# A change to a kernel

A Trainium2 kernel in raw Bass. Each change is traced through the code before it is run; then its result is given, and at the end why.

## The inputs

The reference program's inputs, by name, type and shape:

~~~text
x: float32 [128, 128, 128]
adj: float32 [128, 128, 128]
nodemask: float32 [128, 128]
L0_gnn_W1: float32 [5, 128, 256]
L0_gnn_b1: float32 [5, 256]
L0_gnn_W2: float32 [5, 256, 128]
L0_gnn_b2: float32 [5, 128]
L0_gnn_fusion_w: float32 [5]
L1_gnn_Wq: float32 [128, 128]
L1_gnn_Wk: float32 [128, 128]
L1_gnn_Wv: float32 [128, 128]
L1_gnn_Wo: float32 [128, 128]
L1_gnn_bo: float32 [128]
L2_gnn_W: float32 [128, 128]
L2_gnn_b: float32 [128]
L3_gnn_weight: float32 [5, 128, 128]
L3_gnn_w_ih: float32 [384, 128]
L3_gnn_w_hh: float32 [384, 128]
L3_gnn_b_ih: float32 [384]
L3_gnn_b_hh: float32 [384]
~~~

## The kernel

This version passes the check below. Parts that the changes do not touch are left out, as marked.

~~~python
from contextlib import ExitStack
import concourse.bass as bass
from concourse import mybir
F32 = mybir.dt.float32
ALU = mybir.AluOpType
ACT = mybir.ActivationFunctionType
AX_X = mybir.AxisListType.X
P = 128
GB = 4
NG = 2
W = GB * P
HEADS, DH = 8, 16
NN, NS = 25, 32
GROUPS = [list(range(25)), [0, 1, 2, 3, 4, 5, 6, 7, 8], [0, 9, 10, 11, 12, 13, 14],
          [6, 7, 8, 12, 13, 14], [3, 4, 5, 9, 10, 11]]
NK = len(GROUPS)
LAYERS = 5
LN_EPS, ADJ_EPS = 1e-5, 1e-6
SCALE = float(DH) ** -0.5
PER = dict(
    l0_prep=10 * NG, l0_pow=NG, y_mm=NG, y_t=NG, w1_mm=2 * NG, hid_t=2 * NG, z_mm=2 * NG, z_lo=NG, z_hi=NG,
    o_mm=NG, o_relu=NG, fused=2 * NG, fused_mm=NG, y1=NG,
    ln1=3 * NG, ln1_pow=NG, ln2=3 * NG, ln2_pow=NG, ln3=3 * NG, ln3_pow=NG, x1=NG, x2=NG,
    adjt_mm=NG, adj_t=NG, adj_te=NG, x1t_mm=NG, x1_t=NG, x1_b=NG, k_mm=NG, q_mm=NG, v_mm=NG, k_t=NG, q_t=NG, v_p=NG,
    s_mm=GB * NG, s_max=GB * NG, s_neg=GB * NG, e_act=2 * GB * NG, et_mm=2 * GB * NG, p_t=2 * GB * NG,
    av_mm=GB * NG, o_t=2 * NG, u_mm=2 * NG, den=2 * NG, o_n=2 * NG, ont_mm=2 * NG, on_t=2 * NG, wo_mm=2 * NG, y2=2 * NG,
    deg=3 * NG, deg_pow=NG, dinv=NG, x2t_mm=NG, x2_t=NG, t_mm=NG, t_b=NG, t_d=NG, a_mm=NG, a_relu=NG, y3=NG,
)
PER_GRU = dict(
    a_bin=1, x3=1, x3t_mm=1, h_first=1, h_mm=LAYERS - 1, h_tok=LAYERS - 1,
    agg_mm=LAYERS, agg_t=LAYERS, r_mm=LAYERS, hn_mm=LAYERS, in_mm=LAYERS, zg_mm=LAYERS,
    r_act=LAYERS, u_act=LAYERS, n_act=LAYERS, z_act=LAYERS, rv=LAYERS, rw=LAYERS, hd=LAYERS, he=LAYERS, h_new=LAYERS,
    f_mm=1, y4=1, ln4=3, ln4_pow=1, x4=1,
)
LAG = 3
def attention_steps(half):
    at = (1, half)
    out = [(*at, "x1", 0, 2), (*at, "x1_t", 0, 2), (*at, "qkv", 0, 7)]
    for b in range(GB):
        out += [(*at, "s", b, 4), (*at, "t", b, 3)]
        if b == 2:
            out += [(*at, "on", 0, 2), (*at, "wo", 0, 1)]
        out += [(*at, "a", b, 1)]
        if b == 1:
            out += [(*at, "u", 0, 1)]
    return out + [(*at, "u", 1, 2), (*at, "on", 1, 2), (*at, "wo", 1, 2)]
def first_third_steps(half):
    end, last, start = (1 - half, 1 - half), (2 - half, 1 - half), (0, half)
    return [(*end, "l0_z", 0, 2), (*end, "l0_z", 1, 2), (*end, "l0_out", 0, 2),
            (*last, "x2", 0, 1), (*last, "x2_t", 0, 2), (*last, "l2_t", 0, 4), (*last, "l2_agg", 0, 3),
            (*end, "adj_t", 0, 2), (*end, "l0_add", 0, 3),
            (*start, "l0_prep", 0, 4), (*start, "l0_y", 0, 2), (*start, "l0_hid", 0, 3), (*start, "l0_hid", 1, 3)]
def gated_steps(half):
    this, other, new = (2, half), (3 - half, 1 - half), (2 - half, 1 - half)
    slots = [(*this, 0), (*other, 3), (*this, 1), (*other, 4), (*this, 2)]
    out = []
    for n, (lag, g, layer) in enumerate(slots):
        def step(kind, t):
            return lag, g, kind, layer, t
        if n == 0:
            out += [step("agg", 2)]
        out += [step("r", 2), step("hn", 1)]
        if n + 1 < len(slots):
            nxt = slots[n + 1]
            out += [(*nxt[:2], "turn", nxt[2], 1), step("in", 1), (*nxt[:2], "agg", nxt[2], 1), step("z", 2)]
        else:
            out += [step("in", 1), (*other, "end", 0, 1), (*new, "bin", 0, 0), (*new, "x3", 0, 0), step("z", 2),
                    (*new, "begin", 0, 1), (*other, "out", 0, 0)]
    return out
def body_steps():
    out = []
    for half in range(NG):
        timed = []
        for n, (thread, steps) in enumerate((("A", attention_steps(half)), ("B", first_third_steps(half)), ("R", gated_steps(half)))):
            total, at = sum(s[-1] for s in steps), 0
            for s in steps:
                timed.append((at / total, n, len(timed), thread, s[:-1]))
                at += s[-1]
        out += [(thread, *s) for _, _, _, thread, s in sorted(timed)]
    return out
BODY = body_steps()
SLOTS = [(g, k) for thread, _, g, kind, k in BODY if kind == "agg"]
BEFORE = {slot: SLOTS[n - 1] for n, slot in enumerate(SLOTS)}
LAG_OF = {(g, k): lag for thread, lag, g, kind, k in BODY if kind == "agg"}
def gnn_stack_kernel(nc, x, adj, nodemask, W1, b1, W2, b2, fusion_w, Wq, Wk, Wv, Wo, bo, L2W, L2b,
                     Wl, w_ih, w_hh, b_ih, b_hh, out):
    NB = x.shape[0]
    ITERS = NB // (GB * NG)
    with ExitStack() as ctx:
        def sb(name, shape, dt=F32):
            return ctx.enter_context(nc.sbuf_tensor(name, shape, dt))
        def sem(name):
            return ctx.enter_context(nc.semaphore(name))
        S = {name: sem(name) for name in PER}
        SG = {name: [sem(f"{name}_g{g}") for g in range(NG)] for name in PER_GRU}
        consts_ready, w_in, w_prep, w_mm, w_evac = (sem(n) for n in ("consts_ready", "w_in", "w_prep", "w_mm", "w_evac"))
        wait_over = sem("wait_over")
        w_exp, w_pool = sem("w_exp"), sem("w_pool")
        x_in = [sem(f"x_in{g}") for g in range(NG)]
        small_in = [sem(f"small_in{g}") for g in range(NG)]
        adj_in = [sem(f"adj_in{g}") for g in range(NG)]
        adjr_in = [sem(f"adjr_in{g}") for g in range(NG)]
        km_in = [sem(f"km_in{g}") for g in range(NG)]
        out_done = [sem(f"out_done{g}") for g in range(NG)]
        def wait(eng, name, it, k):
            eng.wait_ge(S[name], it * PER[name] + k)
        def wait_g(eng, name, g, it, k):
            eng.wait_ge(SG[name][g], it * PER_GRU[name] + k)
        def passed(eng):
            eng.sem_inc(wait_over, 1)
        def program(eng, steps):
            def iteration(it, some):
                for thread, lag, g, kind, k in BODY:
                    if not some or 0 <= it - lag < ITERS:
                        steps(it - lag, g, kind, k)
            for it in range(LAG):
                iteration(it, True)
            with eng.Fori(LAG, ITERS) as it:
                iteration(it, False)
            for it in range(ITERS, ITERS + LAG):
                iteration(it, True)
        ident = sb("ident", [P, P])
        ident_small = sb("ident_small", [P, NS])
        member = sb("member", [P, NK, NS])
        member_p = sb("member_p", [P, NK])
        member_x = sb("member_x", [P, NK, NS])
        half_neg = sb("half_neg", [P, NK])
# ... lines 128 to 172 left out
        rs = [[sb(f"rs_{g}{j}", [P, GB]) for j in range(3)] for g in range(NG)]
        x1 = [sb("x1", [P, GB, P])] * NG
        x1b = [sb("x1b", [P, GB, P])] * NG
        x2 = [sb("x2", [P, GB, P])] * NG
        y2 = [sb(f"y2_{g}", [P, GB, P]) for g in range(NG)]
        y3 = [sb(f"y3_{g}", [P, GB, P]) for g in range(NG)]
        adjT = [sb(f"adjT_{g}", [P, GB, P]) for g in range(NG)]
# ... lines 180 to 202 left out
        x3 = [sb(f"x3_{g}", [P, GB, P]) for g in range(NG)]
# ... lines 204 to 206 left out
        agg = [sb(f"agg_{g}", [P, W]) for g in range(NG)]
# ... lines 208 to 218 left out
        def bank(name):
            return ctx.enter_context(nc.psum_tensor(name, [P, 512], F32))
        S0, S1, M0, M1, M2, RT, RA, RB = (bank(n) for n in ("S0", "S1", "M0", "M1", "M2", "RT", "RA", "RB"))
        def cols(t):
            return t[:, :, :].rearrange("p b d -> p (b d)")
        def per_graph(v):
            return v.unsqueeze(2).broadcast_to([P, GB, P])
# ... lines 226 to 228 left out
        WEIGHT_DMAS = 5 + 1 + 1 + 1 + 1 + 1 + 2 + 4 + 2 + 1
        block = ctx.enter_context(nc.Block())
        @block.sync
        def _(sp):
# ... lines 233 to 249 left out
            def load_small(g, it, again):
                b0 = it * (NG * GB) + g * GB
                for b in range(GB):
                    if again and b == 0:
                        wait(sp, "y_mm", it - 1, g + 1)
                    sp.dma_start(adjc[g][NS * b:NS * b + NS, :], adj[bass.ds(b0 + b, 1), 0:NS, 0:NS].rearrange("a n d -> (a n) d"))\
                        .then_inc(small_in[g], 16)
                    sp.dma_start(xs[g][NS * b:NS * b + NS, :], x[bass.ds(b0 + b, 1), 0:NS, :].rearrange("a n d -> (a n) d"))\
                        .then_inc(small_in[g], 16)
            def load(g, it, again):
                b0 = it * (NG * GB) + g * GB
                if g:
                    wait(sp, "adj_t", it, g)
                    wait(sp, "deg", it, 3 * g)
                elif again:
                    wait(sp, "adj_t", it - 1, NG)
                    wait(sp, "deg", it - 1, 3 * NG)
                sp.dma_start(adjn[g][:, :, :], ar[:, bass.ds(b0, GB), :]).then_inc(adj_in[g], 16)
                if again:
                    wait(sp, "x1", it - 1, g + 1)
                sp.dma_start(xin[g][:, :, :], xr[:, bass.ds(b0, GB), :]).then_inc(x_in[g], 16)
            def load_again(g, it, again):
                b0 = it * (NG * GB) + g * GB
                if again:
                    wait_g(sp, "a_bin", g, it - 1, 1)
                sp.dma_start(adjr[g][:, :, :], ar[:, bass.ds(b0, GB), :]).then_inc(adjr_in[g], 16)
            def spread_keys(g, it):
                wait(sp, "k_t", it, g + 1)
                for h in range(HEADS):
                    r = slice(DH * h, DH * h + DH)
                    sp.dma_start(km[g][r, :, h, :], kT[g][r, :, :]).then_inc(km_in[g], 16)
            def store(g, it):
                b0 = it * (NG * GB) + g * GB
                wait_g(sp, "x4", g, it, 1)
                sp.dma_start(outr[:, bass.ds(b0, GB), :], x4[g][:, :, :]).then_inc(out_done[g], 16)
            ORDER = [(0, 0, "small"), (1, 0, "keys"), (3, 0, "store"), (2, 1, "again"), (0, 0, "load"),
                     (0, 1, "small"), (1, 1, "keys"), (3, 1, "store"), (1, 0, "again"), (0, 1, "load")]
            def iteration(it, some):
                for lag, g, what in ORDER:
                    if some and not 0 <= it - lag < ITERS:
                        continue
                    n = it - lag
                    again = not (some and n == 0)
                    if what == "keys":
                        spread_keys(g, n)
# ... lines 295 to 298 left out
                    elif what == "again":
                        load_again(g, n, again)
                    else:
                        store(g, n)
            for g in range(NG):
# ... lines 304 to 313 left out
        def _(pool):
            n = [0]
            def after(ins):
                n[0] += 1
                ins.then_inc(w_pool, 1)
                pool.wait_ge(w_pool, n[0])
            after(pool.memset(stage[:, BIAS, :], 0.0))
            after(pool.memset(ident[:, :], 0.0))
            after(pool.affine_select(out=ident[:, :], in_=ident[:, :], compare_op=ALU.not_equal, fill=1.0,
                                     base=0, pattern=[[-1, P]], channel_multiplier=1))
            after(pool.memset(member[:, :, :], 0.0))
            for c, nodes in enumerate(GROUPS):
                a = 0
                while a < len(nodes):
                    b = a
                    while b + 1 < len(nodes) and nodes[b + 1] == nodes[b] + 1:
                        b += 1
                    pool.memset(member[:, c, nodes[a]:nodes[b] + 1], 1.0)
                    a = b + 1
            for t in (nat, hid_t, vp[0], km[0], km[1]):
                after(pool.memset(t[tuple([slice(None)] * len(t.shape))], 0.0))
            pool.memset(vp[0][:, :, :, DH:DH + 1], 1.0)
            pool.memset(half_neg[:, :], -0.5).then_inc(consts_ready, 1)
            def root(v, r):
                return pool.tensor_tensor(r[:, :], v[:, :], half_neg[:, 0:GB], ALU.pow)
            def steps(it, g, kind, k):
                if kind == "l0_prep":
                    wait(pool, "l0_prep", it, 10 * g + 5)
                    pool.tensor_tensor(pow0[:, :], deg0_s[:, :], half_neg[:, :], ALU.pow).then_inc(S["l0_pow"], 1)
                elif kind == "l0_add":
                    wait(pool, "ln1", it, 3 * g + 3)
                    root(ve[g][0], rs[g][0]).then_inc(S["ln1_pow"], 1)
                elif kind == "adj_t":
                    wait(pool, "deg", it, 3 * g + 3)
                    root(deg_s[g], deg_p[g]).then_inc(S["deg_pow"], 1)
                elif kind == "x1":
                    wait(pool, "adj_t", it, g + 1)
                    passed(pool)
                    pool.tensor_scalar(cols(adjTe[g]), cols(adjT[g]), 1.0, ADJ_EPS, ALU.mult, ALU.add).then_inc(S["adj_te"], 1)
                elif kind == "x1_t":
                    wait(pool, "x1", it, g + 1)
                    pool.tensor_tensor(x1b[g][:, :, :], x1[g][:, :, :], bo_row[:, :].unsqueeze(1).broadcast_to([P, GB, P]), ALU.add)\
                        .then_inc(S["x1_b"], 1)
                elif kind == "wo" and k == 1:
                    wait(pool, "ln2", it, 3 * g + 3)
                    root(ve[g][1], rs[g][1]).then_inc(S["ln2_pow"], 1)
                elif kind == "l2_t":
                    wait(pool, "t_b", it, g + 1)
                    wait(pool, "dinv", it, g + 1)
                    pool.tensor_tensor(t_d[:, :, :], t_b[:, :, :], per_graph(dinv[g][:, :]), ALU.mult).then_inc(S["t_d"], 1)
                elif kind == "l2_agg":
                    wait(pool, "ln3", it, 3 * g + 3)
                    root(ve[g][2], rs[g][2]).then_inc(S["ln3_pow"], 1)
                elif kind == "z":
                    wait_g(pool, "n_act", g, it, k + 1)
                    pool.tensor_tensor(hd[g][:, :], hT[g][:, :], nn[g][:, :], ALU.subtract).then_inc(SG["hd"][g], 1)
                elif kind == "end":
                    wait_g(pool, "ln4", g, it, 3)
                    root(ve4[g], rs4[g]).then_inc(SG["ln4_pow"][g], 1)
            program(pool, steps)
        @block.scalar
        def _(act):
# ... lines 376 to 378 left out
            def steps(it, g, kind, k):
                n = GB * g + k
                if kind == "l0_y":
                    wait(act, "y_mm", it, g + 1)
                    act.activation(y_t[:, :, :, :].rearrange("p k b n -> p (k b n)"), M2[:, 0:NK * GB * NN], ACT.Copy).then_inc(S["y_t"], 1)
                elif kind == "l0_hid":
                    wait(act, "w1_mm", it, 2 * g + k + 1)
                    for c in range(NK):
# ... lines 387 to 389 left out
                    ins.then_inc(S["hid_t"], 1)
                elif kind == "l0_z" and k == 1:
                    wait(act, "z_mm", it, 2 * g + 2)
                    act.activation(z_s[:, NK - 1, :], M2[:, 0:P], ACT.Copy).then_inc(S["z_hi"], 1)
                elif kind == "l0_out":
                    wait(act, "o_mm", it, g + 1)
                    for c in range(NK):
                        ins = act.activation(o_r[:, c, :, :].rearrange("p b n -> p (b n)"), M2[:, c * GB * NN:(c + 1) * GB * NN],
                                             ACT.Relu, bias=fusion_b2[:, c:c + 1], scale=fusion[:, c:c + 1])
                    ins.then_inc(S["o_relu"], 1)
                elif kind == "adj_t":
                    wait(act, "adjt_mm", it, g + 1)
                    act.activation(cols(adjT[g]), M2[:, :], ACT.Copy).then_inc(S["adj_t"], 1)
                elif kind == "x1_t":
                    wait(act, "x1t_mm", it, g + 1)
                    act.activation(cols(xT[g]), M0[:, :], ACT.Copy).then_inc(S["x1_t"], 1)
                elif kind == "qkv":
                    wait(act, "k_mm", it, g + 1)
                    act.activation(cols(kT[g]), S0[:, :], ACT.Copy).then_inc(S["k_t"], 1)
                elif kind == "s":
                    wait(act, "s_neg", it, n + 1)
                    for h in range(HEADS):
                        S_ = S0 if h < GB else S1
                        ins = act.activation(e_s[:, h, :], S_[:, (h % GB) * P:(h % GB + 1) * P], ACT.Exp,
                                             bias=s_ng[:, h:h + 1], scale=SCALE)
                        if h % GB == GB - 1:
                            ins.then_inc(S["e_act"], 1)
                elif kind == "a" and k % 2:
                    wait(act, "av_mm", it, n + 1)
                    act.activation(o_ts[:, :, :, :].rearrange("p a h q -> p (a h q)"), M0[:, :], ACT.Copy).then_inc(S["o_t"], 1)
                elif kind == "on":
                    wait(act, "ont_mm", it, 2 * g + k + 1)
                    act.activation(on_ts[:, :, :].rearrange("p a q -> p (a q)"), M0[:, 0:2 * P], ACT.Copy).then_inc(S["on_t"], 1)
                elif kind == "x2_t":
                    wait(act, "x2t_mm", it, g + 1)
                    act.activation(cols(x2T[g]), M2[:, :], ACT.Copy).then_inc(S["x2_t"], 1)
                elif kind == "begin":
                    wait_g(act, "x3t_mm", g, it, 1)
                    act.activation(hT[g][:, :], RT[:, :], ACT.Copy).then_inc(SG["h_first"][g], 1)
# ... lines 429 to 431 left out
                elif kind == "r":
                    wait_g(act, "r_mm", g, it, k + 1)
                    act.activation(tr[g][:, :], RA[:, :], ACT.Tanh, bias=b_rz[:, 0:1], scale=0.5).then_inc(SG["r_act"][g], 1)
                elif kind == "hn":
                    wait_g(act, "hn_mm", g, it, k + 1)
                    act.activation(un[g][:, :], RB[:, :], ACT.Identity, bias=b_hn[:, 0:1]).then_inc(SG["u_act"][g], 1)
                elif kind == "z":
# ... lines 439 to 441 left out
                    act.activation(tz[g][:, :], RB[:, :], ACT.Tanh, bias=b_rz[:, 1:2], scale=0.5).then_inc(SG["z_act"][g], 1)
            program(act, steps)
        @block.vector
        def _(dve):
            n = [0]
            def after(ins):
                n[0] += 1
                ins.then_inc(w_prep, 1)
                dve.wait_ge(w_prep, n[0])
# ... lines 451 to 476 left out
            ins.then_inc(w_evac, 1)
            def moments(at, y, st, m, v):
                for b in range(GB):
                    ins = dve.bn_stats(st[:, b, :], y[:, b, :])
                at(ins, 1)
                passed(dve)
                for b in range(GB):
                    ins = dve.bn_aggr(m[:, b, :], st[:, b, :])
                at(ins, 2)
                at(dve.tensor_scalar(v[:, :], m[:, :, 1], LN_EPS, None, ALU.add), 3)
            def front_norm(it, g, j, y):
                name = f"ln{j}"
                def at(ins, k):
                    ins.then_inc(S[name], 1)
                    if k < 3:
                        wait(dve, name, it, 3 * g + k)
                moments(at, y, stats[j - 1], mv[g][j - 1], ve[g][j - 1])
            def last_norm(it, g):
                def at(ins, k):
                    ins.then_inc(SG["ln4"][g], 1)
                    if k < 3:
                        wait_g(dve, "ln4", g, it, k)
                moments(at, y4[g], stats4[g], mv4[g], ve4[g])
            def normalise(o, y, m, r):
                for b in range(GB):
                    ins = dve.tensor_scalar(o[:, b, :], y[:, b, :], m[:, b, 0:1], r[:, b:b + 1], ALU.subtract, ALU.mult)
                return ins
            def steps(it, g, kind, k):
                n = GB * g + k
                if kind == "l0_prep":
                    done = [10 * g]
                    def then(ins):
                        done[0] += 1
                        ins.then_inc(S["l0_prep"], 1)
                        wait(dve, "l0_prep", it, done[0])
                    dve.wait_ge(small_in[g], (it + 1) * (16 * 2 * GB))
                    then(dve.tensor_tensor(a_i[:, :], adjc[g][:, :], ident_small[:, :], ALU.add))
                    then(dve.tensor_tensor(a_m[:, :, :], member[:, :, :], a_i[:, :].unsqueeze(1).broadcast_to([P, NK, NS]), ALU.mult))
                    then(dve.tensor_reduce(deg0[:, :], a_m[:, :, :], AX_X, ALU.add))
                    then(dve.tensor_scalar(deg0_z[:, :], deg0[:, :], 0.0, None, ALU.is_equal))
                    then(dve.tensor_tensor(deg0_s[:, :], deg0[:, :], deg0_z[:, :], ALU.add))
                    wait(dve, "l0_pow", it, g + 1)
                    then(dve.scalar_tensor_tensor(dinv0[:, :], deg0[:, :], 0.0, pow0[:, :], ALU.not_equal, ALU.mult))
                    then(dve.tensor_tensor(dinv0m[:, :], dinv0[:, :], member_p[:, :], ALU.mult))
                    then(dve.tensor_tensor(a_row[:, :, :], a_i[:, :].unsqueeze(1).broadcast_to([P, NK, NS]),
                                           dinv0m[:, :].unsqueeze(2).broadcast_to([P, NK, NS]), ALU.mult))
                    then(dve.transpose(a_col[:, :, :].rearrange("p k n -> p (k n)"), a_row[:, :, :].rearrange("p k n -> p (k n)")))
                    for q in range(GB):
                        r = slice(NS * q, NS * q + NS)
                        ins = dve.tensor_tensor(nat[r, :, q, :], a_col[r, :, 0:NN],
                                                dinv0m[r, :].unsqueeze(2).broadcast_to([NS, NK, NN]), ALU.mult)
                    then(ins)
                elif kind == "l0_z" and k == 0:
                    wait(dve, "z_mm", it, 2 * g + 1)
                    dve.tensor_copy(z_s[:, 0:GB, :].rearrange("p k d -> p (k d)"), M2[:, :]).then_inc(S["z_lo"], 1)
                elif kind == "l0_out":
                    wait(dve, "o_relu", it, g + 1)
                    dve.tensor_tensor(o_m[:, :, :, :], o_r[:, :, :, :],
                                      member[:, :, 0:NN].unsqueeze(2).broadcast_to([P, NK, GB, NN]), ALU.mult).then_inc(S["fused"], 1)
                    wait(dve, "fused", it, 2 * g + 1)
                    dve.tensor_reduce(f_t[:, :], o_m[:, :, :, :].rearrange("p k b n -> p (b n) k"), AX_X, ALU.add)\
                        .then_inc(S["fused"], 1)
                elif kind == "l0_add":
                    dve.wait_ge(x_in[g], (it + 1) * 16)
                    wait(dve, "fused_mm", it, g + 1)
                    dve.tensor_tensor(xin[g][0:NN, :, :].rearrange("p b d -> p (b d)"), M2[0:NN, :],
                                      xin[g][0:NN, :, :].rearrange("p b d -> p (b d)"), ALU.add).then_inc(S["y1"], 1)
                    wait(dve, "y1", it, g + 1)
                    front_norm(it, g, 1, xin[g])
                elif kind == "adj_t":
                    dve.wait_ge(adj_in[g], (it + 1) * 16)
                    dve.tensor_reduce(deg[g][:, :], adjn[g][:, :, :], AX_X, ALU.add).then_inc(S["deg"], 1)
                    wait(dve, "deg", it, 3 * g + 1)
                    dve.tensor_scalar(deg_z[g][:, :], deg[g][:, :], 0.0, None, ALU.is_equal).then_inc(S["deg"], 1)
                    wait(dve, "deg", it, 3 * g + 2)
                    dve.tensor_tensor(deg_s[g][:, :], deg[g][:, :], deg_z[g][:, :], ALU.add).then_inc(S["deg"], 1)
                elif kind == "x1":
                    wait(dve, "ln1_pow", it, g + 1)
                    normalise(x1[g], xin[g], mv[g][0], rs[g][0]).then_inc(S["x1"], 1)
                elif kind == "x2":
                    wait(dve, "ln2_pow", it, g + 1)
                    normalise(x2[g], y2[g], mv[g][1], rs[g][1]).then_inc(S["x2"], 1)
                    wait(dve, "deg_pow", it, g + 1)
                    dve.scalar_tensor_tensor(dinv[g][:, :], deg[g][:, :], 0.0, deg_p[g][:, :], ALU.not_equal, ALU.mult)\
                        .then_inc(S["dinv"], 1)
                elif kind == "qkv":
                    wait(dve, "q_mm", it, g + 1)
                    dve.tensor_copy(cols(qT[g]), S1[:, :]).then_inc(S["q_t"], 1)
                    wait(dve, "v_mm", it, g + 1)
                    dve.tensor_copy(vp[g][:, :, :, 0:DH], M1[:, :].rearrange("p (b h d) -> p b h d", b=GB, h=HEADS))\
                        .then_inc(S["v_p"], 1)
                elif kind == "s":
                    wait(dve, "s_mm", it, n + 1)
                    dve.tensor_reduce(s_mx[:, 0:GB], S0[:, :].rearrange("p (h k) -> p h k", h=GB), AX_X, ALU.max)
                    dve.tensor_reduce(s_mx[:, GB:HEADS], S1[:, :].rearrange("p (h k) -> p h k", h=GB), AX_X, ALU.max)\
                        .then_inc(S["s_max"], 1)
                    wait(dve, "s_max", it, n + 1)
                    dve.tensor_scalar(s_ng[:, :], s_mx[:, :], -SCALE, None, ALU.mult).then_inc(S["s_neg"], 1)
                elif kind == "t":
                    wait(dve, "adj_te", it, g + 1)
                    for j, S_ in enumerate((S0, S1)):
                        wait(dve, "et_mm", it, 2 * n + j + 1)
                        dve.tensor_tensor(p_s[:, GB * j:GB * j + GB, :], S_[:, :].rearrange("p (h q) -> p h q", h=GB),
                                          adjTe[g][:, k, :].unsqueeze(1).broadcast_to([P, GB, P]), ALU.mult).then_inc(S["p_t"], 1)
                elif kind == "u":
# ... lines 582 to 585 left out
                    dve.tensor_tensor(o_ns[:, :, :, :], o4[:, :, :, 0:DH],
                                      den[:, :, :].unsqueeze(3).broadcast_to([P, 2, HEADS, DH]), ALU.mult).then_inc(S["o_n"], 1)
                elif kind == "wo":
                    wait(dve, "x1_b", it, g + 1)
                    wait(dve, "wo_mm", it, 2 * g + k + 1)
                    dve.tensor_tensor(y2[g][:, 2 * k:2 * k + 2, :].rearrange("p a d -> p (a d)"), M1[:, 0:2 * P],
                                      x1b[g][:, 2 * k:2 * k + 2, :].rearrange("p a d -> p (a d)"), ALU.add).then_inc(S["y2"], 1)
                    if k == 1:
                        wait(dve, "y2", it, 2 * g + 2)
                        front_norm(it, g, 2, y2[g])
                elif kind == "l2_t":
                    wait(dve, "t_mm", it, g + 1)
                    dve.tensor_tensor(t_b[:, :, :], M2[:, :].rearrange("p (b d) -> p b d", b=GB),
                                      l2b_row[:, :].unsqueeze(1).broadcast_to([P, GB, P]), ALU.add).then_inc(S["t_b"], 1)
                elif kind == "l2_agg":
                    wait(dve, "a_mm", it, g + 1)
                    wait(dve, "x2", it, g + 1)
                    dve.scalar_tensor_tensor(a_r[:, :, :], M2[:, :].rearrange("p (b d) -> p b d", b=GB), 0.0,
                                             per_graph(dinv[g][:, :]), ALU.max, ALU.mult).then_inc(S["a_relu"], 1)
                    wait(dve, "a_relu", it, g + 1)
                    dve.tensor_tensor(cols(y3[g]), cols(a_r), cols(x2[g]), ALU.add).then_inc(S["y3"], 1)
                    wait(dve, "y3", it, g + 1)
                    front_norm(it, g, 3, y3[g])
                elif kind == "bin":
                    dve.wait_ge(adjr_in[g], (it + 1) * 16)
                    dve.tensor_scalar(cols(a_bin[g]), cols(adjr[g]), 0.0, None, ALU.not_equal).then_inc(SG["a_bin"][g], 1)
                elif kind == "x3":
                    wait(dve, "ln3_pow", it, g + 1)
                    normalise(x3[g], y3[g], mv[g][2], rs[g][2]).then_inc(SG["x3"][g], 1)
                elif kind == "agg":
                    wait_g(dve, "agg_mm", g, it, k + 1)
                    dve.tensor_copy(agg[g][:, :], RT[:, :]).then_inc(SG["agg_t"][g], 1)
                elif kind == "hn":
                    wait_g(dve, "r_act", g, it, k + 1)
                    wait_g(dve, "u_act", g, it, k + 1)
# ... lines 621 to 646 left out
        def _(pe):
            def turn(o, i, rows=P):
                return pe.transpose(o, i, ident[0:rows, 0:rows])
            pe.wait_ge(consts_ready, 1)
            pe.wait_ge(w_in, 16 * WEIGHT_DMAS)
            banks = [S0, S1, M0, M1, RT]
            for i in range(18):
                ins = turn(banks[i // 4][:, (i % 4) * P:(i % 4 + 1) * P], stage[:, i, :])
                if i % 4 == 3 or i == 17:
                    ins.then_inc(w_mm, 1)
# ... lines 657 to 660 left out
            pe.wait_ge(w_evac, 7)
            def gate(o, l, c, w, g, last):
                if c is not None:
                    ins = pe.matmul(o[:, :], comp[:, l, c * P:(c + 1) * P], agg[g][:, :], start=True, stop=w is None)
                if w is not None:
                    ins = pe.matmul(o[:, :], w, hT[g][:, :], start=c is None, stop=True)
                ins.then_inc(SG[last][g], 1)
            def slot_before(name, it, g, k):
                g2, k2 = BEFORE[g, k]
                back = LAG_OF[g2, k2] - LAG_OF[g, k] + (SLOTS.index((g, k)) == 0)
                if not (isinstance(it, int) and not 0 <= it - back < ITERS):
                    wait_g(pe, name, g2, it - back, k2 + 1)
            def steps(it, g, kind, k):
                n = GB * g + k
                if kind == "l0_y":
                    wait(pe, "l0_prep", it, 10 * g + 10)
                    pe.wait_ge(small_in[g], (it + 1) * (16 * 2 * GB))
                    if not (isinstance(it, int) and it + g == 0):
                        wait(pe, "y1", it + g - 1, 2 - g)
                    pe.matmul(M2[:, 0:NK * GB * NN], xs[g][:, :], nat[:, :, :, :].rearrange("p k b n -> p (k b n)"),
                              start=True, stop=True).then_inc(S["y_mm"], 1)
                elif kind == "l0_hid":
                    if k == 0:
                        wait(pe, "y_t", it, g + 1)
                    else:
                        wait(pe, "hid_t", it, 2 * g + 1)
                    for c in range(NK):
                        ins = pe.matmul(M2[:, c * GB * NN:(c + 1) * GB * NN], W1s[:, c, k * P:(k + 1) * P],
                                        y_t[:, c, :, :].rearrange("p b n -> p (b n)"), start=True, stop=True)
                    ins.then_inc(S["w1_mm"], 1)
                elif kind == "l0_z":
                    if k == 0:
                        wait(pe, "hid_t", it, 2 * g + 2)
                    else:
                        wait(pe, "z_lo", it, g + 1)
                    for c in (range(GB) if k == 0 else [NK - 1]):
                        for h in range(2):
                            ins = pe.matmul(M2[:, (c % GB) * P:(c % GB + 1) * P], hid_t[:, h, c, :, :].rearrange("p b n -> p (b n)"),
                                            W2s[:, c, h, :], start=(h == 0), stop=(h == 1))
                    ins.then_inc(S["z_mm"], 1)
                elif kind == "l0_out":
                    wait(pe, "z_hi", it, g + 1)
                    for c in range(NK):
                        ins = pe.matmul(M2[:, c * GB * NN:(c + 1) * GB * NN], z_s[:, c, :],
                                        nat[:, c, :, :].rearrange("p b n -> p (b n)"), start=True, stop=True)
                    ins.then_inc(S["o_mm"], 1)
                elif kind == "adj_t":
                    pe.wait_ge(adj_in[g], (it + 1) * 16)
                    if isinstance(it, int) and it == 0:
                        wait(pe, "o_relu", it, g + 1)
                    else:
                        wait(pe, "a_relu", it - 1, g + 1)
                    for q in range(GB):
                        ins = turn(M2[:, q * P:(q + 1) * P], adjn[g][:, q, :])
                    ins.then_inc(S["adjt_mm"], 1)
                elif kind == "l0_add":
                    wait(pe, "fused", it, 2 * g + 2)
                    wait(pe, "adj_t", it, g + 1)
                    for q in range(GB):
                        ins = pe.matmul(M2[0:NN, q * P:(q + 1) * P], f_t[:, q * NN:(q + 1) * NN], ident[:, :], start=True, stop=True)
                    ins.then_inc(S["fused_mm"], 1)
                elif kind == "x1_t":
                    wait(pe, "x1", it, g + 1)
                    for q in range(GB):
                        ins = turn(M0[:, q * P:(q + 1) * P], x1[g][:, q, :])
                    ins.then_inc(S["x1t_mm"], 1)
                elif kind == "qkv":
                    wait(pe, "x1_t", it, g + 1)
                    pe.matmul(S0[:, :], wT[:, WK, :], cols(xT[g]), start=True, stop=True).then_inc(S["k_mm"], 1)
                    pe.matmul(S1[:, :], wT[:, WQ, :], cols(xT[g]), start=True, stop=True).then_inc(S["q_mm"], 1)
                    for q in range(GB):
                        ins = pe.matmul(M1[:, q * P:(q + 1) * P], xT[g][:, q, :], wT[:, WV, :], start=True, stop=True)
                    ins.then_inc(S["v_mm"], 1)
                elif kind == "s":
                    if k == 0:
                        wait(pe, "k_t", it, g + 1)
                        wait(pe, "q_t", it, g + 1)
                        pe.wait_ge(km_in[g], (it + 1) * (16 * HEADS))
                    else:
                        wait(pe, "p_t", it, 2 * n)
                    for j, S_ in enumerate((S0, S1)):
                        ins = pe.matmul(S_[:, :], qT[g][:, k, :], km[g][:, k, GB * j:GB * j + GB, :].rearrange("p h k -> p (h k)"),
                                        start=True, stop=True)
                    ins.then_inc(S["s_mm"], 1)
                elif kind == "t":
                    for j, S_ in enumerate((S0, S1)):
                        wait(pe, "e_act", it, 2 * n + j + 1)
                        for h in range(GB):
                            ins = turn(S_[:, h * P:(h + 1) * P], e_s[:, GB * j + h, :])
                        ins.then_inc(S["et_mm"], 1)
                elif kind == "a":
                    if k == 0:
                        wait(pe, "v_p", it, g + 1)
                    if k == 2:
                        wait(pe, "on_t", it, 2 * g + 1)
                    for h in range(HEADS):
                        wait(pe, "p_t", it, 2 * n + h // GB + 1) if h % GB == 0 else None
                        c = (k % 2) * 2 * P + (h // GB) * P
                        r = NS * (h % GB)
                        ins = pe.matmul(M0[r:r + NS, c:c + P], vp[g][:, k, h, :], p_s[:, h, :], start=True, stop=True)
                    ins.then_inc(S["av_mm"], 1)
                elif kind == "u":
                    wait(pe, "o_t", it, 2 * g + k + 1)
                    if k == 0:
                        wait(pe, "v_p", it, g + 1)
                    else:
                        wait(pe, "y2", it, 2 * g + 1)
                    for j in range(4):
                        ins = turn(M1[:, j * P:(j + 1) * P], o_ts[:, j // 2, j % 2, :])
                    ins.then_inc(S["u_mm"], 1)
                elif kind == "on":
                    wait(pe, "o_n", it, 2 * g + k + 1)
                    for j in range(2):
                        ins = turn(M0[:, j * P:(j + 1) * P], o_ns[:, j, :, :].rearrange("p h d -> p (h d)"))
                    ins.then_inc(S["ont_mm"], 1)
                elif kind == "wo":
                    wait(pe, "on_t", it, 2 * g + k + 1)
                    for j in range(2):
                        ins = pe.matmul(M1[:, j * P:(j + 1) * P], on_ts[:, j, :], wT[:, WO, :], start=True, stop=True)
                    ins.then_inc(S["wo_mm"], 1)
                elif kind == "x2_t":
                    wait(pe, "x2", it, g + 1)
                    if not (isinstance(it, int) and it + 1 == ITERS):
                        wait(pe, "o_relu", it + 1, g + 1)
                    for q in range(GB):
                        ins = turn(M2[:, q * P:(q + 1) * P], x2[g][:, q, :])
                    ins.then_inc(S["x2t_mm"], 1)
                elif kind == "l2_t":
                    wait(pe, "x2_t", it, g + 1)
                    for q in range(GB):
                        ins = pe.matmul(M2[:, q * P:(q + 1) * P], x2T[g][:, q, :], wT[:, WL2, :], start=True, stop=True)
                    ins.then_inc(S["t_mm"], 1)
                elif kind == "l2_agg":
                    wait(pe, "t_d", it, g + 1)
                    for q in range(GB):
                        ins = pe.matmul(M2[:, q * P:(q + 1) * P], adjT[g][:, q, :], t_d[:, q, :], start=True, stop=True)
                    ins.then_inc(S["a_mm"], 1)
                elif kind == "begin":
                    wait_g(pe, "x3", g, it, 1)
                    if not (isinstance(it, int) and it + g == 0):
                        wait_g(pe, "agg_t", 1 - g, it + g - 1, 3)
                    for q in range(GB):
# ... lines 803 to 843 left out
_INS = ['x', 'adj', 'nodemask', 'L0_gnn_W1', 'L0_gnn_b1', 'L0_gnn_W2', 'L0_gnn_b2', 'L0_gnn_fusion_w', 'L1_gnn_Wq',
        'L1_gnn_Wk', 'L1_gnn_Wv', 'L1_gnn_Wo', 'L1_gnn_bo', 'L2_gnn_W', 'L2_gnn_b', 'L3_gnn_weight', 'L3_gnn_w_ih',
        'L3_gnn_w_hh', 'L3_gnn_b_ih', 'L3_gnn_b_hh']
def kernel(**inputs):
# ... lines 848 to 853 left out
    for name in _INS:
        a = _np.ascontiguousarray(inputs[name])
        arrays[f"in_{name}_dram"] = a
        args.append(nc.dram_tensor(f"in_{name}_dram", a.shape, _mybir.dt.from_np(a.dtype), kind="ExternalInput").ap())
    args.append(nc.dram_tensor("out_0_dram", inputs["x"].shape, _mybir.dt.float32, kind="ExternalOutput").ap())
# ... lines 859 to 862 left out
~~~

## The check

Each version is built for the chip and then run in the instruction-level simulator with its race detector on. The run must end, and the outputs must be finite and agree with the reference within bounds. A version can fail by a data race, a semaphore race, a deadlock, NaN or inf, wrong values, a read of memory that it has not written, or a refusal by the build. The simulator fills memory that was never written with NaN and refuses most reads of bytes that still belong to an earlier tile. The race detector takes semaphore waits and drains, with what follows from them, as order. Queue order serves between TensorE's matmuls and transposes, except in the row-tile case below; on another engine it does not order a compute instruction's write after an earlier compute instruction's read, whatever the distance. It also counts as data races, when nothing orders them, two engines on one PSUM bank and 32-partition quadrant, reads included; two matmuls from different row tiles of one tiling mode into one bank and quadrant; and two Pool instructions in which different Q7 cores both read or both write the same 16 partitions, the cores being counted from each operand's start partition. A wait on an engine's compute instruction covers its earlier compute instructions. Most reads of SBUF or PSUM bytes last written under another tensor's name are refused, padding included.

## Change 1, to the kernel above

~~~diff
--- before.py
+++ after.py
@@ -33,49 +33,53 @@
     f_mm=1, y4=1, ln4=3, ln4_pow=1, x4=1,
 )
 LAG = 3
+TIMES = dict(
+    A=[1, 2, 7, 4, 4, 1, 4, 4, 1, 1, 4, 4, 2, 1, 1, 4, 4, 1, 2, 2, 2],
+    B=[2, 2, 2, 1, 2, 4, 3, 2, 3, 2, 2, 1, 2, 3, 3],
+    R=[2, 2, 1, 1, 1, 1, 2, 2, 1, 1, 1, 1, 2, 2, 1, 1, 1, 1, 2, 2, 1, 1, 1, 1, 2, 2, 1, 1, 1, 0, 0, 2, 1, 0],
+)
 def attention_steps(half):
     at = (1, half)
-    out = [(*at, "x1", 0, 2), (*at, "x1_t", 0, 2), (*at, "qkv", 0, 7)]
+    out = [(*at, "te", 0), (*at, "x1_t", 0), (*at, "qkv", 0)]
     for b in range(GB):
-        out += [(*at, "s", b, 4), (*at, "t", b, 3)]
+        out += [(*at, "s", b), (*at, "t", b)]
         if b == 2:
-            out += [(*at, "on", 0, 2), (*at, "wo", 0, 1)]
-        out += [(*at, "a", b, 1)]
+            out += [(*at, "on", 0), (*at, "wo", 0)]
+        out += [(*at, "a", b)]
         if b == 1:
-            out += [(*at, "u", 0, 1)]
-    return out + [(*at, "u", 1, 2), (*at, "on", 1, 2), (*at, "wo", 1, 2)]
+            out += [(*at, "u", 0)]
+    return out + [(*at, "u", 1), (*at, "on", 1), (*at, "wo", 1)]
 def first_third_steps(half):
     end, last, start = (1 - half, 1 - half), (2 - half, 1 - half), (0, half)
-    return [(*end, "l0_z", 0, 2), (*end, "l0_z", 1, 2), (*end, "l0_out", 0, 2),
-            (*last, "x2", 0, 1), (*last, "x2_t", 0, 2), (*last, "l2_t", 0, 4), (*last, "l2_agg", 0, 3),
-            (*end, "adj_t", 0, 2), (*end, "l0_add", 0, 3),
-            (*start, "l0_prep", 0, 4), (*start, "l0_y", 0, 2), (*start, "l0_hid", 0, 3), (*start, "l0_hid", 1, 3)]
+    return [(*end, "l0_z", 0), (*end, "l0_z", 1), (*end, "l0_out", 0),
+            (*last, "x2", 0), (*last, "x2_t", 0), (*last, "l2_t", 0), (*last, "l2_agg", 0),
+            (*end, "adj_t", 0), (*end, "l0_add", 0),
+            (*start, "l0_deg", 0), (*end, "x1", 0), (*start, "l0_prep", 0), (*start, "l0_y", 0), (*start, "l0_hid", 0), (*start, "l0_hid", 1)]
 def gated_steps(half):
     this, other, new = (2, half), (3 - half, 1 - half), (2 - half, 1 - half)
     slots = [(*this, 0), (*other, 3), (*this, 1), (*other, 4), (*this, 2)]
     out = []
     for n, (lag, g, layer) in enumerate(slots):
-        def step(kind, t):
-            return lag, g, kind, layer, t
+        def step(kind):
+            return lag, g, kind, layer
         if n == 0:
-            out += [step("agg", 2)]
-        out += [step("r", 2), step("hn", 1)]
+            out += [step("agg")]
+        out += [step("r"), step("hn")]
         if n + 1 < len(slots):
             nxt = slots[n + 1]
-            out += [(*nxt[:2], "turn", nxt[2], 1), step("in", 1), (*nxt[:2], "agg", nxt[2], 1), step("z", 2)]
+            out += [(*nxt[:2], "turn", nxt[2]), step("in"), (*nxt[:2], "agg", nxt[2]), step("z")]
         else:
-            out += [step("in", 1), (*other, "end", 0, 1), (*new, "bin", 0, 0), (*new, "x3", 0, 0), step("z", 2),
-                    (*new, "begin", 0, 1), (*other, "out", 0, 0)]
+            out += [step("in"), (*other, "end", 0), (*new, "bin", 0), (*new, "x3", 0), step("z"),
+                    (*new, "begin", 0), (*other, "out", 0)]
     return out
 def body_steps():
     out = []
     for half in range(NG):
         timed = []
         for n, (thread, steps) in enumerate((("A", attention_steps(half)), ("B", first_third_steps(half)), ("R", gated_steps(half)))):
-            total, at = sum(s[-1] for s in steps), 0
-            for s in steps:
-                timed.append((at / total, n, len(timed), thread, s[:-1]))
-                at += s[-1]
+            times = TIMES[thread]
+            for i, s in enumerate(steps):
+                timed.append((sum(times[:i]) / sum(times), n, i, thread, s))
         out += [(thread, *s) for _, _, _, thread, s in sorted(timed)]
     return out
 BODY = body_steps()
@@ -337,7 +341,7 @@
             def root(v, r):
                 return pool.tensor_tensor(r[:, :], v[:, :], half_neg[:, 0:GB], ALU.pow)
             def steps(it, g, kind, k):
-                if kind == "l0_prep":
+                if kind == "l0_deg":
                     wait(pool, "l0_prep", it, 10 * g + 5)
                     pool.tensor_tensor(pow0[:, :], deg0_s[:, :], half_neg[:, :], ALU.pow).then_inc(S["l0_pow"], 1)
                 elif kind == "l0_add":
@@ -346,7 +350,7 @@
                 elif kind == "adj_t":
                     wait(pool, "deg", it, 3 * g + 3)
                     root(deg_s[g], deg_p[g]).then_inc(S["deg_pow"], 1)
-                elif kind == "x1":
+                elif kind == "te":
                     wait(pool, "adj_t", it, g + 1)
                     passed(pool)
                     pool.tensor_scalar(cols(adjTe[g]), cols(adjT[g]), 1.0, ADJ_EPS, ALU.mult, ALU.add).then_inc(S["adj_te"], 1)
@@ -503,18 +507,20 @@
                 return ins
             def steps(it, g, kind, k):
                 n = GB * g + k
-                if kind == "l0_prep":
-                    done = [10 * g]
+                if kind in ("l0_deg", "l0_prep"):
+                    done = [10 * g + (5 if kind == "l0_prep" else 0)]
                     def then(ins):
                         done[0] += 1
                         ins.then_inc(S["l0_prep"], 1)
                         wait(dve, "l0_prep", it, done[0])
+                if kind == "l0_deg":
                     dve.wait_ge(small_in[g], (it + 1) * (16 * 2 * GB))
                     then(dve.tensor_tensor(a_i[:, :], adjc[g][:, :], ident_small[:, :], ALU.add))
                     then(dve.tensor_tensor(a_m[:, :, :], member[:, :, :], a_i[:, :].unsqueeze(1).broadcast_to([P, NK, NS]), ALU.mult))
                     then(dve.tensor_reduce(deg0[:, :], a_m[:, :, :], AX_X, ALU.add))
                     then(dve.tensor_scalar(deg0_z[:, :], deg0[:, :], 0.0, None, ALU.is_equal))
                     then(dve.tensor_tensor(deg0_s[:, :], deg0[:, :], deg0_z[:, :], ALU.add))
+                elif kind == "l0_prep":
                     wait(dve, "l0_pow", it, g + 1)
                     then(dve.scalar_tensor_tensor(dinv0[:, :], deg0[:, :], 0.0, pow0[:, :], ALU.not_equal, ALU.mult))
                     then(dve.tensor_tensor(dinv0m[:, :], dinv0[:, :], member_p[:, :], ALU.mult))
~~~

### Trace

1. The hunks in order.
 - `TIMES` replaces the weights inside the step tuples: 21 entries for A, 15 for B, 34 for R. Tuples become (lag, g, kind, k).
 - Thread A starts with "te" instead of "x1". Thread B gains "l0_deg" and "x1" at `end`, before "l0_prep".
 - `body_steps` sorts by prefix sums of `TIMES`.
 - Pool: the pow0 step is keyed "l0_deg", and the adjTe step is keyed "te".
 - DVE: the "l0_prep" chain splits after its fifth increment. The DVE "x1" code is unchanged but runs at thread B's place. It touches x1 (one buffer for both g), xin, mv, rs and semaphore x1.

2. List lengths. Thread A is 3 steps, then s, t, a for four graphs (12), u0, on0, wo0 (3), and u1, on1, wo1 (3), which makes 21. Thread B is 9 + 6 = 15. Thread R is 1 + 4*6 + 9 = 34. The sums are 56, 34 and 42. Each output is (thread, lag, g, kind, k), which unpacks in `for thread, lag, g, kind, k in BODY`. No index error arises.

3. Places within a half.
 - A: te 0, x1_t 1/56 = .018, qkv 3/56 = .054, wo0 39/56 = .696, u1 50/56, on1 52/56, wo1 54/56 = .964.
 - B: l0_z0 0, l0_z1 2/34 = .059, adj_t 16/34, l0_add 18/34 = .529, l0_deg 21/34, x1 23/34 = .676, l0_prep 25/34.
 - R: agg 0, r 2/42 = .048, x3 39/42 = .929, begin 41/42.

4. The l0_prep count. `done = [10 * g + (5 if kind == "l0_prep" else 0)]` gives 1 to 5 in l0_deg and 6 to 10 in l0_prep for g=0. For g=1 it gives 11 to 15 and 16 to 20. Pool waits for 10*g+5, and PE waits for 10*g+10. The DVE half at l0_prep first waits for l0_pow, which Pool issues in the earlier step l0_deg. The increments stay in order and no cycle appears. The following `elif kind == "l0_z"` chain hangs on the second `if`, so it is intact.

5. Does x1 arrive before its readers? `end` is (1-half, 1-half). In body 0, half 1, DVE writes x1 for iteration 0, g=0; body 1, half 0 reads it at x1_t. In body 1, half 0, `end` = (1,1) writes x1 for iteration 0, g=1; half 1 reads it. Semaphore x1 rises in the order g0, g1, g0. This closes on the values.

6. x1 is one buffer. Is the write for g=1 in half 0 after the reads of g=0? The PE reads are at x1_t (.018). DVE passed `wait(dve, "fused_mm", it, g + 1)` at l0_add, and that increment stands behind x1_t on PE. Pool's x1_b is also at .018. DVE waits for ln1_pow, which Pool issues at .529. Both reads are covered by waits that exist in every body where this x1 runs.

7. x1b is also one buffer, and DVE reads it at wo0 and wo1. Pool rewrites it at the next half's x1_t after waiting for x1. That x1 is now issued at .676, before wo1, so it no longer covers the read. However, Pool at `kind == "wo" and k == 1` runs `wait(pool, "ln2", it, 3 * g + 3)`, and ln2 follows y2 on DVE. That wait stands before Pool's next x1_t. It closes by ln2.

8. What else leaned on x1 being issued at the head of the half? PE waits for x1 in x1_t, and the new half's writes to M0, S0, S1 and M1 follow it.
 - M0: last read by ACT for on_t at on1. PE took `wait(pe, "on_t", it, 2 * g + k + 1)` at wo1. Closed.
 - S0 and S1: last read by DVE for p_t at k=3. PE "a" with k=3 waits for p_t 2*n+1 and 2*n+2. Closed.
 - M1: last read by DVE at wo1: `dve.tensor_tensor(y2[g][:, 2 * k:2 * k + 2, :]..., M1[:, 0:2 * P], ...).then_inc(S["y2"], 1)`. The next PE write is in qkv: `pe.matmul(M1[:, q * P:(q + 1) * P], xT[g][:, q, :], wT[:, WV, :], ...)`. Which PE wait covers the y2 with k=1?

9. PE waits on y2 only in "u" with k=1: `wait(pe, "y2", it, 2 * g + 1)`. That covers the k=0 half-read only. qkv itself has one wait, `wait(pe, "x1_t", it, g + 1)`. ACT's x1_t waits for x1t_mm, and PE's x1_t waits for x1. Before the change, DVE issued x1 of the new half after wo1 of the old half, so the chain x1 → x1t_mm → x1_t → qkv carried the order. Now x1 for that half was incremented at .676 of the preceding half, before wo1 at .964. The chain carries nothing about wo1.

10. Can thread R replace it in a steady body? At frac 0 DVE issues the agg copy of RT with agg_t, which is after the old wo1 on DVE. PE's r at .048 reads agg and stands before qkv at .054. Its wait is in the part left out (partly left out: steps), so a cover is likely there but unseen.

11. Body it=1 in the prologue, where `0 <= it - lag < ITERS` filters the steps. Half 0 runs attention for iteration 0, g=0. Half 1 runs attention for iteration 0, g=1. Thread R in half 1 has `this` = (2,1), iteration -1, which is skipped. `other` = (2,0) is iteration -1, also skipped. Only `new` = (1,0) runs, with begin at .976 of half 1, long after qkv. At the end of half 0, `new` = (2,1) is iteration -1, so its begin is skipped too. Thread R therefore gives PE no wait here, whatever the hidden lines hold.

12. The remaining PE waits between wo1 (iteration 0, g=0) and the V matmul (iteration 0, g=1), with numbers:
 - l0_z k=0 for (0,0), iteration 1: waits for hid_t, PER 4, value 4+2 = 6. ACT issued it at 31/34 = .912 of half 0, behind w1_mm. It says nothing of DVE's wo1.
 - x1_t: waits for x1 >= 2, met at .676 of half 0.
 - qkv: waits for x1_t >= 2, from ACT, whose own wait is x1t_mm >= 2.
 - l0_z k=1, whose z_lo wait would cover DVE's earlier work, is at .059 and comes after qkv at .054.
 No path leads from the DVE instruction that raises y2 to 2 to the PE write of M1.

13. Are the accesses really conflicting? DVE reads M1 columns 0 to 255 on 128 partitions. PE writes M1 columns 0 to 511 on 128 partitions. These are the same bytes and the same bank and quadrants. The Trainium skill's PSUM page states that nothing in hardware arbitrates a bank shared by TensorE and VectorE, and that it must be guarded by semaphore. PE queue order does not bind DVE. If V lands first, y2 of graphs 2 and 3 would also take wrong data, but the missing order is itself reported.

14. Remaining places. SP's load waits for x1 of it-1 before refilling xin. x1 is still the last reader of xin, and it comes earlier, so neither a race nor a stall follows. rs[g][0] and mv[g][0] are kept per g. Their rewrite follows the next l0_add, behind DVE's own ln1 sequence and Pool's ln1 wait. Pool's te waits for adj_t, issued by ACT in the half before. Step dependencies still point backward in BODY, so no deadlock is found.

15. Weighing. Splitting the degree chain and moving x1 keep their own data ordered. The move removes an order between DVE's last M1 read of one half and PE's V matmul of the next, and none is left in prologue body 1, half 1. No other fault comes before it. The forecast is a data race on bank M1.

Verdict before the run: it fails with a data race (chance of passing: 5 in 100).

### Result

The version failed with a data race.

~~~text
PsumBankConflict: PSUM bank conflict (core 0): PE WRITE(M1) and the earlier DVE READ(M1) both use PSUM bank 3, partitions 0-31, and nothing orders them: the earlier instruction is DVE instruction #130 and engine PE is only synchronized with DVE instructions through #129.
Prior Instruction I-2077 : DVE TensorTensor wait:S[wo_mm]>=2 out=[dt.float32@y2_0_set+256:[[512, 128], [1, 256]]] in=[dt.float32@M1_set:[[512, 128], [1, 256]], dt.float32@x1b_set+256:[[512, 128], [1, 256]]] op=AluOpType.add  update:S[y2]++1
Current Instruction I-4431 :  PE Matmult out=[dt.float32@M1_set:[[512, 128], [1, 128]]] in=[dt.float32@wT_set+256:[[2304, 128], [1, 128]], dt.float32@xT_set:[[512, 128], [1, 128]]] start_tensor_calc=True stop_tensor_calc=True tile_size=(128, 128) tile_position=(0, 0) 
~~~

## Trying a fix

Steps 8 to 12 found this. DVE #130, with `S[wo_mm]>=2`, writes `y2_0_set+256`: wo k=1 of g=0. PE is synchronized only through #129, so its V matmul lacks that order. It needs y2 >= 4*it + 2*g; only M1's writer needs it.

~~~diff
--- before.py
+++ after.py
@@ -735,4 +735,6 @@
                     pe.matmul(S0[:, :], wT[:, WK, :], cols(xT[g]), start=True, stop=True).then_inc(S["k_mm"], 1)
                     pe.matmul(S1[:, :], wT[:, WQ, :], cols(xT[g]), start=True, stop=True).then_inc(S["q_mm"], 1)
+                    if not (isinstance(it, int) and it + g == 0):
+                        wait(pe, "y2", it, 2 * g)
                     for q in range(GB):
                         ins = pe.matmul(M1[:, q * P:(q + 1) * P], xT[g][:, q, :], wT[:, WV, :], start=True, stop=True)
~~~

The wait asks for 4*it + 2*g increments, exactly those of all earlier halves, the last being the DVE read of M1 at wo k=1. That step stands earlier in BODY, so no cycle arises, and the next y2 increment follows this half's wo_mm. Only the very first half skips it. The printed uses of x1, x1b, M0, S0 and S1 keep their order; a second lost order in left-out lines is the remaining risk. Chance of passing: 88 in 100.

The patched version passed the check.

The run confirms the wait before the V matmuls under the race detector; the version was not run on a chip. It cures the fault: V now follows the last y2 of the half before. The K and Q matmuls keep their place, so no part of the change is undone. Given up is V's freedom to run ahead of that M1 read, which was the fault.

## Why change 1 failed

Where DVE reads a PSUM bank and PE rewrites it on the same 32-partition quadrant, the two need an order through waits, direct or carried by a chain, since queue order on PE does not bind DVE. Before the change `wait(pe, "x1", it, g + 1)` gave it by accident: DVE raised x1 only after the old half's last M1 read.

The Trainium skill's PSUM page says that the hardware does not arbitrate such a pair: it raises PSUM_COLLISION, and colliding reads return wrong data. The result on a chip can be wrong when the two overlap.

The trace in hindsight. The forecast was right. Steps 8, 9, 11 and 12 decided it and hold. Step 10 left a cover by thread R open because its wait lies in left-out lines. The failing run settles that doubt for the prologue body of step 11, and the patched version passed with the wait that step 9 found missing.

To carry over. When a step that raises a semaphore is moved earlier in its engine's order, list the earlier instructions of that engine which its waiters relied on, and check each buffer and PSUM bank that they touch for another wait, including in the filtered prologue bodies.
